# Replacing the broadcast initial cell state by a folded first-step gate bias in both FFN scans

A Trainium2 kernel in raw Bass, reviewed for correctness before it was run.

## The reference

~~~python
import numpy as np
import jax
import jax.numpy as jnp
def _softmax(x, axis=-1):
    return jax.nn.softmax(x, axis=axis)
def _gelu(x):
    return jax.nn.gelu(x, approximate=True)
def _silu(x):
    return jax.nn.silu(x)
def _sigmoid(x):
    return jax.nn.sigmoid(x)
def _layernorm(x, axis=-1, eps=1e-05):
    m = jnp.mean(x, axis=axis, keepdims=True)
    v = jnp.var(x, axis=axis, keepdims=True)
    return (x - m) / jnp.sqrt(v + eps)
def _scatter_add(tgt, idx, src, axis=0):
    return tgt.at[idx].add(src)
def _segment_sum(src, seg, n):
    return jax.ops.segment_sum(src, seg, n)
kernel_name = 'mk_macaron_d1_jaxref_r8_10ed35'
def setup_inputs(seed: int=0):
    np.random.seed(seed)
    _w = jnp.asarray
    def _L0_attn_setup():
        import jax, jax.numpy as jnp
        import numpy as np
        D_MODEL = 128
        BATCH = 8
        SEQ = 256
        LN_EPS = 1e-05
        def _layernorm(z, w, b):
            m = jnp.mean(z, axis=-1, keepdims=True)
            v = jnp.mean(jnp.square(z - m), axis=-1, keepdims=True)
            return (z - m) * jax.lax.rsqrt(v + LN_EPS) * w + b
        def _reference_tuple_inner(x, ln_w, ln_b, tmk, tmv, tmr, decay_w, Wk, Wv, Wr, Wo):
            xn = _layernorm(x, ln_w, ln_b)
            prev = jnp.pad(xn[:, :-1, :], ((0, 0), (1, 0), (0, 0)))
            xk = xn * tmk + prev * (1.0 - tmk)
            xv = xn * tmv + prev * (1.0 - tmv)
            xr = xn * tmr + prev * (1.0 - tmr)
            k = jnp.einsum('btd,ed->bte', xk, Wk)
            v = jnp.einsum('btd,ed->bte', xv, Wv)
            r = jax.nn.sigmoid(jnp.einsum('btd,ed->bte', xr, Wr))
            decay = jax.nn.sigmoid(decay_w)
            kv = (k * v).swapaxes(0, 1)
            def step(S, kv_t):
                S_new = decay * S + kv_t
                return (S_new, S_new)
            S0 = jnp.zeros((x.shape[0], x.shape[2]), x.dtype)
            final_S, S_seq = jax.lax.scan(step, S0, kv)
            S_seq = S_seq.swapaxes(0, 1)
            out = x + r * jnp.einsum('btd,ed->bte', S_seq, Wo)
            return (out, final_S, S_seq)
        key = jax.random.key(seed)
        ks = jax.random.split(key, 8)
        scale = 0.1 / np.sqrt(D_MODEL)
        x = jax.random.normal(ks[0], (BATCH, SEQ, D_MODEL), dtype=jnp.float32)
        return {'x': x, 'ln_w': jnp.ones((D_MODEL,), jnp.float32), 'ln_b': jnp.zeros((D_MODEL,), jnp.float32), 'tmk': jnp.ones((D_MODEL,), jnp.float32) * 0.9, 'tmv': jnp.ones((D_MODEL,), jnp.float32) * 0.9, 'tmr': jnp.ones((D_MODEL,), jnp.float32) * 0.9, 'decay_w': jnp.full((D_MODEL,), -0.5, jnp.float32) + 0.1 * jax.random.normal(ks[1], (D_MODEL,), jnp.float32), 'Wk': scale * jax.random.normal(ks[2], (D_MODEL, D_MODEL), jnp.float32), 'Wv': scale * jax.random.normal(ks[3], (D_MODEL, D_MODEL), jnp.float32), 'Wr': scale * jax.random.normal(ks[4], (D_MODEL, D_MODEL), jnp.float32), 'Wo': scale * jax.random.normal(ks[5], (D_MODEL, D_MODEL), jnp.float32)}
    _L0_attn_in = _L0_attn_setup()
    def _L0_ffn_setup():
        import jax, jax.numpy as jnp
        import numpy as np
        from jax import lax
        T, B, I, M, O = (32, 64, 128, 128, 128)
        def _xavier(key, shape):
            fan_out, fan_in = shape
            limit = float(np.sqrt(6.0 / (fan_in + fan_out)))
            return jax.random.uniform(key, shape, jnp.float32, -limit, limit)
        key = jax.random.key(seed)
        ks = jax.random.split(key, 9)
        x = jax.random.normal(ks[0], (T, B, I), jnp.float32)
        return {'x': x, 'wf': _xavier(ks[1], (M, I)), 'uf': _xavier(ks[2], (M, M)), 'bf': jnp.zeros((M,), jnp.float32), 'wi': _xavier(ks[3], (M, I)), 'ui': _xavier(ks[4], (M, M)), 'bi': jnp.zeros((M,), jnp.float32), 'wc': _xavier(ks[5], (M, I)), 'uc': _xavier(ks[6], (M, M)), 'bc': jnp.zeros((M,), jnp.float32), 'wo': _xavier(ks[7], (O, I)), 'uo': _xavier(ks[8], (O, M)), 'bo': jnp.zeros((O,), jnp.float32), 'in_c': jnp.zeros((M,), jnp.float32)}
    _L0_ffn_in = _L0_ffn_setup()
    _d = {'L0_attn_x': _L0_attn_in['x'], 'L0_attn_ln_w': _L0_attn_in['ln_w'], 'L0_attn_ln_b': _L0_attn_in['ln_b'], 'L0_attn_tmk': _L0_attn_in['tmk'], 'L0_attn_tmv': _L0_attn_in['tmv'], 'L0_attn_tmr': _L0_attn_in['tmr'], 'L0_attn_decay_w': _L0_attn_in['decay_w'], 'L0_attn_Wk': _L0_attn_in['Wk'], 'L0_attn_Wv': _L0_attn_in['Wv'], 'L0_attn_Wr': _L0_attn_in['Wr'], 'L0_attn_Wo': _L0_attn_in['Wo'], 'L0_ffn_wf': _L0_ffn_in['wf'], 'L0_ffn_uf': _L0_ffn_in['uf'], 'L0_ffn_bf': _L0_ffn_in['bf'], 'L0_ffn_wi': _L0_ffn_in['wi'], 'L0_ffn_ui': _L0_ffn_in['ui'], 'L0_ffn_bi': _L0_ffn_in['bi'], 'L0_ffn_wc': _L0_ffn_in['wc'], 'L0_ffn_uc': _L0_ffn_in['uc'], 'L0_ffn_bc': _L0_ffn_in['bc'], 'L0_ffn_wo': _L0_ffn_in['wo'], 'L0_ffn_uo': _L0_ffn_in['uo'], 'L0_ffn_bo': _L0_ffn_in['bo'], 'L0_ffn_in_c': _L0_ffn_in['in_c']}
    _x0 = _d['L0_attn_x']
    _d['L0_attn_x'] = jax.random.normal(jax.random.fold_in(jax.random.key(seed), 1), (8, 512, 128), dtype=_x0.dtype)
    del _x0
    return _d
def reference(L0_attn_x, L0_attn_ln_w, L0_attn_ln_b, L0_attn_tmk, L0_attn_tmv, L0_attn_tmr, L0_attn_decay_w, L0_attn_Wk, L0_attn_Wv, L0_attn_Wr, L0_attn_Wo, L0_ffn_wf, L0_ffn_uf, L0_ffn_bf, L0_ffn_wi, L0_ffn_ui, L0_ffn_bi, L0_ffn_wc, L0_ffn_uc, L0_ffn_bc, L0_ffn_wo, L0_ffn_uo, L0_ffn_bo, L0_ffn_in_c):
    def _L0_attn_ref(x, ln_w, ln_b, tmk, tmv, tmr, decay_w, Wk, Wv, Wr, Wo):
        import jax, jax.numpy as jnp
        import numpy as np
        D_MODEL = 128
        BATCH = 8
        SEQ = 256
        LN_EPS = 1e-05
        def _layernorm(z, w, b):
            m = jnp.mean(z, axis=-1, keepdims=True)
            v = jnp.mean(jnp.square(z - m), axis=-1, keepdims=True)
            return (z - m) * jax.lax.rsqrt(v + LN_EPS) * w + b
        def _reference_tuple_inner(x, ln_w, ln_b, tmk, tmv, tmr, decay_w, Wk, Wv, Wr, Wo):
            xn = _layernorm(x, ln_w, ln_b)
            prev = jnp.pad(xn[:, :-1, :], ((0, 0), (1, 0), (0, 0)))
            xk = xn * tmk + prev * (1.0 - tmk)
            xv = xn * tmv + prev * (1.0 - tmv)
            xr = xn * tmr + prev * (1.0 - tmr)
            k = jnp.einsum('btd,ed->bte', xk, Wk)
            v = jnp.einsum('btd,ed->bte', xv, Wv)
            r = jax.nn.sigmoid(jnp.einsum('btd,ed->bte', xr, Wr))
            decay = jax.nn.sigmoid(decay_w)
            kv = (k * v).swapaxes(0, 1)
            def step(S, kv_t):
                S_new = decay * S + kv_t
                return (S_new, S_new)
            S0 = jnp.zeros((x.shape[0], x.shape[2]), x.dtype)
            final_S, S_seq = jax.lax.scan(step, S0, kv)
            S_seq = S_seq.swapaxes(0, 1)
            out = x + r * jnp.einsum('btd,ed->bte', S_seq, Wo)
            return (out, final_S, S_seq)
        return _reference_tuple_inner(x, ln_w, ln_b, tmk, tmv, tmr, decay_w, Wk, Wv, Wr, Wo)[0]
    def _L0_ffn_ref(x, wf, uf, bf, wi, ui, bi, wc, uc, bc, wo, uo, bo, in_c):
        import jax, jax.numpy as jnp
        import numpy as np
        from jax import lax
        T, B, I, M, O = (32, 64, 128, 128, 128)
        def _xavier(key, shape):
            fan_out, fan_in = shape
            limit = float(np.sqrt(6.0 / (fan_in + fan_out)))
            return jax.random.uniform(key, shape, jnp.float32, -limit, limit)
        batch = x.shape[1]
        c0 = jnp.broadcast_to(in_c, (batch, in_c.shape[0]))
        def step(c, xt):
            ft = jax.nn.sigmoid(xt @ wf.T + c @ uf.T + bf)
            it = jax.nn.sigmoid(xt @ wi.T + c @ ui.T + bi)
            gt = jnp.tanh(xt @ wc.T + c @ uc.T + bc)
            c = ft * c + it * gt
            return (c, None)
        c_final, _ = lax.scan(step, c0, x)
        h = jnp.tanh(jnp.einsum('tbi,oi->tbo', x, wo) + c_final @ uo.T + bo)
        return h
    x = L0_attn_x
    x = x + 0.5 * _L0_ffn_ref(_layernorm(x, axis=-1), L0_ffn_wf, L0_ffn_uf, L0_ffn_bf, L0_ffn_wi, L0_ffn_ui, L0_ffn_bi, L0_ffn_wc, L0_ffn_uc, L0_ffn_bc, L0_ffn_wo, L0_ffn_uo, L0_ffn_bo, L0_ffn_in_c)
    x = x + _L0_attn_ref(_layernorm(x, axis=-1), L0_attn_ln_w, L0_attn_ln_b, L0_attn_tmk, L0_attn_tmv, L0_attn_tmr, L0_attn_decay_w, L0_attn_Wk, L0_attn_Wv, L0_attn_Wr, L0_attn_Wo)
    x = x + 0.5 * _L0_ffn_ref(_layernorm(x, axis=-1), L0_ffn_wf, L0_ffn_uf, L0_ffn_bf, L0_ffn_wi, L0_ffn_ui, L0_ffn_bi, L0_ffn_wc, L0_ffn_uc, L0_ffn_bc, L0_ffn_wo, L0_ffn_uo, L0_ffn_bo, L0_ffn_in_c)
    return x
_drawn_inputs = setup_inputs
def setup_inputs(seed=0):
    import zlib
    import numpy as np
    out = dict(_drawn_inputs(seed))
    spreads = {'L0_attn_ln_w': (1.0, 0.6),
     'L0_attn_ln_b': (0.0, 0.8),
     'L0_attn_tmk': (0.8999999761581421, 0.6),
     'L0_attn_tmv': (0.8999999761581421, 0.6),
     'L0_attn_tmr': (0.8999999761581421, 0.6),
     'L0_ffn_bf': (0.0, 0.8),
     'L0_ffn_bi': (0.0, 0.8),
     'L0_ffn_bc': (0.0, 0.1),
     'L0_ffn_bo': (0.0, 0.1),
     'L0_ffn_in_c': (0.0, 0.8)}
    factors = {'L0_attn_decay_w': 200.0,
     'L0_attn_Wk': 8.0,
     'L0_attn_Wv': 8.0,
     'L0_attn_Wr': 8.0,
     'L0_attn_Wo': 8.0}
    for name, (base, spread) in spreads.items():
        noise = np.random.default_rng([zlib.crc32(name.encode()), seed]).standard_normal(out[name].shape)
        drawn = base * np.exp(spread * noise) if base else spread * noise
        out[name] = jnp.asarray(drawn.astype(out[name].dtype))
    for name, factor in factors.items():
        out[name] = (out[name] * factor).astype(out[name].dtype)
    return out
~~~

## The kernel before

This version passed the check below.

~~~python
from contextlib import ExitStack
import concourse.bass as bass
from concourse import mybir
F32 = mybir.dt.float32
F32R = mybir.dt.float32r
ALU = mybir.AluOpType
ACT = mybir.ActivationFunctionType
P = 128
T = 8
N = 512
NT = N // P
HALF = N // 2
EPS = 1e-5
WEIGHTS = ["wi", "wc", "wf", "wo", "ui", "uc", "uf", "uo", "Wk", "Wv", "Wr", "Wo"]
VECTORS = ["bi", "bc", "bf", "bo", "in_c", "decay_w", "ln_w", "ln_b", "tmk", "tmv", "tmr"]
GATES = 3
def macaron_kernel(nc, x, out, weights, vectors):
    ctx = ExitStack()
    with ctx:
        def sb(name, shape, dt=F32):
            return ctx.enter_context(nc.sbuf_tensor(name, shape, dt))
        def sem(name):
            return ctx.enter_context(nc.semaphore(name))
        X = sb("X", [P, T, NT, P])
        H = sb("H", [P, T, N])
        w_t = sb("w_t", [P, len(WEIGHTS), P])
        wx_hi, wx_lo = sb("wx_hi", [P, 4, P], F32R), sb("wx_lo", [P, 4, P], F32R)
        wc_hi, wc_lo = sb("wc_hi", [P, 4, P], F32R), sb("wc_lo", [P, 4, P], F32R)
        mix = sb("mix", [P, 6, P])
        mix_hi, mix_lo = sb("mix_hi", [P, 6, P], F32R), sb("mix_lo", [P, 6, P], F32R)
        v_cols = sb("v_cols", [P, len(VECTORS)])
        tm_cols = sb("tm_cols", [P, 6])
        decay = sb("decay", [P, 1])
        ident = sb("ident", [P, P])
        minus_half = sb("minus_half", [P, NT])
        bn = sb("bn", [P, 3, 2, NT, 6])
        mv = sb("mv", [P, 3, 2, NT, 2])
        sc = sb("sc", [P, 3, 2, 8, NT])
        y_rows = sb("y_rows", [P, 2, NT, P])
        x_hi, x_lo = sb("x_hi", [P, T, N], F32R), sb("x_lo", [P, T, N], F32R)
        gate = sb("gate", [P, GATES, N])
        ig, fc, c = sb("ig", [P, N]), sb("fc", [P, N]), sb("c", [P, N])
        c_hi, c_lo = sb("c_hi", [P, N], F32R), sb("c_lo", [P, N], F32R)
        x1 = sb("x1", [P, 2, NT, P])
        z_rows = sb("z_rows", [P, 2, NT, P])
        res = sb("res", [P, 2, NT, P])
        a = sb("a", [P, N])
        a_hi, a_lo = sb("a_hi", [P, 2, N + 2], F32R), sb("a_lo", [P, 2, N + 2], F32R)
        k_sb, kv, s_sb = sb("k_sb", [P, N]), sb("kv", [P, N]), sb("s_sb", [P, N])
        r_sb, ro = sb("r_sb", [P, N]), sb("ro", [P, N])
        bank = [ctx.enter_context(nc.psum_tensor(f"bank{i}", [P, N], F32)) for i in range(8)]
        ps_t0 = bank[0:2]
        ps_t = bank[0]
        ps_h = bank[1:5]
        ps_half = [bank[2:5], bank[5:8]]
        ps_k, ps_v, ps_r, ps_o = bank[1], bank[2], bank[3], bank[4]
        ps_gate = bank[5:8]
        ps_last = bank[1:5] + bank[0:1] + bank[5:8]
        S = {}
        def s(name):
            if name not in S:
                S[name] = sem(name)
            return S[name]
        V = {n: v_cols[:, i:i + 1] for i, n in enumerate(VECTORS)}
        gate_bias = [V["bi"], V["bc"], V["bf"]]
        gate_fn = [ACT.Sigmoid, ACT.Tanh, ACT.Sigmoid]
        def wait(eng, name, value):
            if isinstance(value, int) and value <= 0:
                return
            eng.wait_ge(s(name), value)
        def run_slots(eng, slot, first, loop_from, loop_to, last):
            for i in range(first, loop_from):
                slot(i, i % 2)
            if loop_to > loop_from:
                assert (loop_to - loop_from) % 2 == 0 and loop_from % 2 == 0
                if LOOPS:
                    with eng.Fori(loop_from, loop_to - 1, 2) as i:
                        slot(i, 0)
                        slot(i + 1, 1)
                else:
                    for i in range(loop_from, loop_to):
                        slot(i, i % 2)
            for i in range(loop_to, last):
                slot(i, i % 2)
        def y2_tiles(t):
            return (range(NT), range(0)) if not isinstance(t, int) or t < T - 1 else (range(NT // 2), range(NT // 2, NT))
        def flat(tile):
            return tile.rearrange("p n d -> p (n d)")
        block = ctx.enter_context(nc.Block())
        def load_weights(eng, group):
            eng.dma_start(w_t[:, 4 * group:4 * group + 4], weights[:, 4 * group:4 * group + 4]).then_inc(s(f"w{group}_loaded"), 16)
        @block.sync
        def _(sp):
            sp.dma_start(X[:, 0], x[0]).then_inc(s("x0_loaded"), 16)
            load_weights(sp, 0)
            sp.dma_start(X[:, 1], x[1]).then_inc(s("x1_loaded"), 16)
            for t in range(2, T):
                sp.dma_start(X[:, t], x[t]).then_inc(s(f"x{t}_loaded"), 16)
            load_weights(sp, 2)
            for t in range(T):
                sp.wait_ge(s("out_ready"), t + 1)
                sp.dma_start(out[t], X[:, t]).then_inc(s("stored"), 16)
            sp.wait_ge(s("stored"), 16 * T)
        @block.scalar
        def _(act):
            sc_e = nc.scalar
            act.dma_start(v_cols[:], vectors).then_inc(s("v_loaded"), 16)
            load_weights(act, 1)
            def normalise(dst, src, ln, par, scale_at, bias_at, done, tiles=range(NT)):
                for n in tiles:
                    i = sc_e.activation(dst[:, n], src[:, n], ACT.Identity,
                                        scale=sc[:, ln, par, scale_at, n:n + 1], bias=sc[:, ln, par, bias_at, n:n + 1])
                if n == NT - 1 or len(tiles) < NT and done == "y2":
                    i.then_inc(s(done), 1)
            act.wait_ge(s("v_loaded"), 16)
            sc_e.activation(decay[:], V["decay_w"], ACT.Sigmoid).then_inc(s("decay_ready"), 1)
            act.wait_ge(s("w1_loaded"), 16)
            sc_e.activation(flat(wc_hi[:]), flat(w_t[:, 4:8]), ACT.Copy).then_inc(s("wc_hi"), 1)
            def y0(t, par, tiles=range(NT)):
                if isinstance(t, int) and t >= T:
                    return
                wait(act, "sc0", t + 1)
                wait(act, "t0", t - 1)
                normalise(y_rows[:, par], X[:, t], 0, par, 1, 3, "y0", tiles)
            def hi0(t, par):
                if isinstance(t, int) and t >= T:
                    return
                wait(act, "t0", t + 1)
                sc_e.activation(x_hi[:, t], ps_t0[par][:], ACT.Copy).then_inc(s("x0_hi"), 1)
            y0(0, 0)
            hi0(0, 0)
            y0(1, 1)
            def slot0(t, par):
                for hf in range(2):
                    cols = slice(hf * HALF, (hf + 1) * HALF)
                    for g in range(GATES):
                        wait(act, f"gate1_mm{hf}", GATES * t + g + 1)
                        wait(act, f"ig1_{hf}" if g < 2 else f"fc1_{hf}", t)
                        sc_e.activation(gate[:, g, cols], ps_half[hf][g][:, :HALF], gate_fn[g],
                                        bias=gate_bias[g]).then_inc(s(f"gate1_{hf}"), 1)
                    if isinstance(t, int) and t == 0:
                        if hf == 0:
                            hi0(1, 1)
                            y0(2, 0)
                        else:
                            hi0(2, 0)
                            y0(3, 1)
                    else:
                        if hf == 0:
                            hi0(t + 2, par)
                        y0(t + 3, 1 - par, range(2 * hf, 2 * hf + 2))
            run_slots(act, slot0, 0, 2, T - 4, T)
            def tanh1(t):
                wait(act, "h1_mm", t + 1)
                sc_e.activation(H[:, t], ps_h[t % 4][:], ACT.Tanh, bias=V["bo"]).then_inc(s("h1"), 1)
            def z1(t, par):
                wait(act, "sc1", t + 1)
                wait(act, "t1", t - 1)
                normalise(z_rows[:, par], x1[:, par], 1, par, 1, 3, "z1")
            def a1(t, par):
                wait(act, "t1", t + 1)
                wait(act, "a_lo", t)
                wait(act, "r_mm", t - 1)
                ps = ps_t if isinstance(t, int) and t == 0 else ps_r
                sc_e.activation(a[:], ps[:], ACT.Identity, scale=V["ln_w"], bias=V["ln_b"]).then_inc(s("a"), 1)
                sc_e.activation(a_hi[:, par, 2:], ps[:], ACT.Identity, scale=V["ln_w"], bias=V["ln_b"]).then_inc(s("a_hi"), 1)
            for t in range(4):
                tanh1(t)
            z1(0, 0)
            tanh1(4)
            tanh1(5)
            a1(0, 0)
            tanh1(6)
            tanh1(7)
            def slot1(t, par):
                tp, qpar = t - 1, 1 - par
                now = not (isinstance(t, int) and t >= T)
                nxt = not (isinstance(t, int) and t + 1 >= T)
                before = not (isinstance(t, int) and t < 1)
                if now:
                    wait(act, "k_mm", t + 1)
                    wait(act, "kv", t)
                    sc_e.activation(k_sb[:], ps_k[:], ACT.Copy).then_inc(s("k"), 1)
                if nxt:
                    z1(t + 1, qpar)
                if before:
                    wait(act, "sc2", tp + 1)
                    wait(act, "t2", tp - 1)
                    normalise(y_rows[:, qpar], X[:, tp], 2, qpar, 1, 3, "y2", y2_tiles(tp)[0])
                if now:
                    wait(act, "r_mm", t + 1)
                    wait(act, "ro", t)
                    sc_e.activation(r_sb[:], ps_r[:], ACT.Sigmoid).then_inc(s("r"), 1)
                if before:
                    wait(act, "t2", tp + 1)
                    sc_e.activation(x_hi[:, tp], ps_t[:], ACT.Copy).then_inc(s("x2_hi"), 1)
                if nxt:
                    a1(t + 1, qpar)
                if before:
                    for g in range(GATES):
                        wait(act, "gate2_mm", GATES * tp + g + 1)
                        wait(act, "ig2" if g < 2 else "fc2", tp)
                        sc_e.activation(gate[:, g], ps_gate[g][:], gate_fn[g],
                                        bias=gate_bias[g]).then_inc(s("gate2"), 1)
            run_slots(act, slot1, 0, 2, 6, T + 1)
            for t in range(T):
                wait(act, "h2_mm", t + 1)
                sc_e.activation(H[:, t], ps_last[t][:], ACT.Tanh, bias=V["bo"]).then_inc(s("h2"), 1)
        @block.gpsimd
        def _(pool):
            g_e = nc.gpsimd
            g_e.memset(ident[:], 0.0).then_inc(s("pool_init"), 1)
            g_e.memset(minus_half[:], -0.5).then_inc(s("pool_init"), 1)
            pool.wait_ge(s("pool_init"), 2)
            g_e.affine_select(out=ident[:], in_=ident[:], compare_op=ALU.not_equal, fill=1.0,
                              base=0, pattern=[[-1, P]], channel_multiplier=1).then_inc(s("ident_ready"), 1)
            def chain(ops, own, t, done_at):
                for n, op in enumerate(ops):
                    i = op()
                    if n + 1 in done_at:
                        i.then_inc(s(done_at[n + 1]), 1)
                        if n + 1 < len(ops):
                            wait(pool, done_at[n + 1], t + 1)
                    else:
                        i.then_inc(s(own), 1)
                        wait(pool, own, (len(ops) - len(done_at)) * t + n + 1 - sum(d <= n for d in done_at))
            def scalars(ln, t, par, own, done, used):
                mean, var = mv[:, ln, par, :, 0], mv[:, ln, par, :, 1]
                q = [sc[:, ln, par, i] for i in range(8)]
                wait(pool, used, t - 1)
                by, plus = (1.0 + EPS, EPS * EPS) if ln == 1 else (1.0, EPS)
                ops = [
                    lambda: g_e.tensor_scalar(q[0], var, by, plus, ALU.mult, ALU.add),
                    lambda: g_e.tensor_tensor(q[1], q[0], minus_half[:], ALU.pow),
                    lambda: g_e.tensor_scalar(q[2], mean, -1.0, 0.0, ALU.mult, ALU.add),
                    lambda: g_e.tensor_tensor(q[3], q[2], q[1], ALU.mult),
                ]
                if ln == 1:
                    ops += [
                        lambda: g_e.tensor_scalar(q[4], var, 1.0, EPS, ALU.mult, ALU.add),
                        lambda: g_e.tensor_tensor(q[7], q[4], minus_half[:], ALU.pow),
                        lambda: g_e.tensor_tensor(q[6], q[2], q[7], ALU.mult),
                        lambda: g_e.tensor_scalar(q[5], q[7], 1.0, 1.0, ALU.mult, ALU.add),
                    ]
                chain(ops, own, t, {4: done, 8: "sc1b"} if ln == 1 else {4: done})
            def sc0(t, par):
                if isinstance(t, int) and t >= T:
                    return
                wait(pool, "mv0", t + 1)
                scalars(0, t, par, "own0", "sc0", "y0")
            for t in range(4):
                sc0(t, t % 2)
            def mix_part(t):
                if t in (1, 2, 3):
                    j = t - 1
                    for prev in range(2):
                        i = g_e.tensor_scalar(mix[:, 2 * j + prev], w_t[:, 8 + j], tm_cols[:, 2 * j + prev:2 * j + prev + 1],
                                              0.0, ALU.mult, ALU.add)
                    if j == 2:
                        i.then_inc(s("mix_ready"), 1)
                if t == 5:
                    g_e.tensor_scalar(flat(mix_hi[:]), flat(mix[:]), 1.0, 0.0, ALU.mult, ALU.add).then_inc(s("mix_hi"), 1)
                if t == 6:
                    pool.wait_ge(s("mix_hi"), 1)
                    g_e.tensor_tensor(flat(mix_lo[:]), flat(mix[:]), flat(mix_hi[:]).bitcast(F32), ALU.subtract).then_inc(s("mix_lo"), 1)
            pool.wait_ge(s("w2_loaded"), 16)
            pool.wait_ge(s("tm_ready"), 1)
            def slot0(t, par):
                if t == 5:
                    pool.wait_ge(s("mix_ready"), 1)
                for hf in range(2):
                    cols = slice(hf * HALF, (hf + 1) * HALF)
                    wait(pool, f"gate1_{hf}", GATES * t + 2)
                    wait(pool, f"c1_{hf}", t)
                    g_e.tensor_tensor(ig[:, cols], gate[:, 0, cols], gate[:, 1, cols],
                                      ALU.mult).then_inc(s(f"ig1_{hf}"), 1)
                    if hf == (1 if t == 0 else 0):
                        sc0(t + 4, par)
                mix_part(t)
            run_slots(pool, slot0, 0, 2, 2, T)
            def res1(t, par):
                wait(pool, "sc1b", t + 1)
                wait(pool, "x2", t - 1)
                for n in range(NT):
                    i = g_e.tensor_scalar(res[:, par, n], x1[:, par, n], sc[:, 1, par, 5, n:n + 1],
                                          sc[:, 1, par, 6, n:n + 1], ALU.mult, ALU.add)
                i.then_inc(s("res1"), 1)
            def sc1(t, par):
                wait(pool, "mv1", t + 1)
                scalars(1, t, par, "own1", "sc1", "z1")
            sc1(0, 0)
            res1(0, 0)
            sc1(1, 1)
            def slot1(t, par):
                tp, qpar = t - 1, 1 - par
                nxt = not (isinstance(t, int) and t + 1 >= T)
                nxt2 = not (isinstance(t, int) and t + 2 >= T)
                before = not (isinstance(t, int) and t < 1)
                if before:
                    wait(pool, "mv2", tp + 1)
                    scalars(2, tp, qpar, "own2", "sc2", "y2")
                if nxt:
                    res1(t + 1, qpar)
                if nxt2:
                    sc1(t + 2, par)
                if before and not (isinstance(t, int) and tp >= T - 2):
                    wait(pool, "gate2", GATES * tp + 2)
                    wait(pool, "c2", tp)
                    g_e.tensor_tensor(ig[:], gate[:, 0], gate[:, 1], ALU.mult).then_inc(s("ig2"), 1)
            run_slots(pool, slot1, 0, 2, 6, T + 1)
        @block.vector
        def _(dve):
            v_e = nc.vector
            def stats(src, ln, t, par, own, done, used):
                wait(dve, used, t - 1)
                for n in range(NT):
                    i = v_e.bn_stats(bn[:, ln, par, n], src[:, n])
                i.then_inc(s(own), 1)
                wait(dve, own, t + 1)
                for n in range(NT):
                    i = v_e.bn_aggr(mv[:, ln, par, n], bn[:, ln, par, n])
                i.then_inc(s(done), 1)
            def bn_part(src, ln, par, n, own):
                i = v_e.bn_stats(bn[:, ln, par, n], src[:, n])
                if n == NT - 1:
                    i.then_inc(s(own), 1)
            def aggregate_part(ln, par, n, done):
                i = v_e.bn_aggr(mv[:, ln, par, n], bn[:, ln, par, n])
                if n == NT - 1:
                    i.then_inc(s(done), 1)
            def stats0(t, par):
                if isinstance(t, int) and t >= T:
                    return
                wait(dve, f"x{t}_loaded", 16)
                stats(X[:, t], 0, t, par, "bn0", "mv0", "sc0")
            def lo0(t, par):
                if isinstance(t, int) and t >= T:
                    return
                wait(dve, "x0_hi", t + 1)
                v_e.tensor_tensor(x_lo[:, t], ps_t0[par][:], x_hi[:, t].bitcast(F32),
                                  ALU.subtract).then_inc(s("x0_lo"), 1)
            v_e.memset(ig[:], 0.0)
            v_e.memset(a_hi[:, :, 0:2].bitcast(F32), 0.0)
            v_e.memset(a_lo[:, :, 0:2].bitcast(F32), 0.0).then_inc(s("pad_ready"), 1)
            stats0(0, 0)
            stats0(1, 1)
            dve.wait_ge(s("v_loaded"), 16)
            v_e.tensor_copy(c[:], V["in_c"].to_broadcast([P, N])).then_inc(s("c_init"), 1)
            dve.wait_ge(s("c_init"), 1)
            v_e.tensor_copy(c_hi[:], c[:]).then_inc(s("c_init"), 1)
            dve.wait_ge(s("c_init"), 2)
            v_e.tensor_tensor(c_lo[:], c[:], c_hi[:].bitcast(F32), ALU.subtract).then_inc(s("c_init"), 1)
            dve.wait_ge(s("w0_loaded"), 16)
            v_e.tensor_copy(flat(wx_hi[:]), flat(w_t[:, 0:4])).then_inc(s("wx_hi"), 1)
            dve.wait_ge(s("wx_hi"), 1)
            v_e.tensor_tensor(flat(wx_lo[:]), flat(w_t[:, 0:4]), flat(wx_hi[:]).bitcast(F32), ALU.subtract).then_inc(s("wx_ready"), 1)
            dve.wait_ge(s("wc_hi"), 1)
            v_e.tensor_tensor(flat(wc_lo[:]), flat(w_t[:, 4:8]), flat(wc_hi[:]).bitcast(F32), ALU.subtract).then_inc(s("wc_ready"), 1)
            for j, name in enumerate(("tmk", "tmv", "tmr")):
                v_e.tensor_copy(tm_cols[:, 2 * j:2 * j + 1], V[name])
                i = v_e.tensor_scalar(tm_cols[:, 2 * j + 1:2 * j + 2], V[name], -1.0, 1.0, ALU.mult, ALU.add)
            i.then_inc(s("tm_ready"), 1)
            stats0(2, 0)
            lo0(0, 0)
            stats0(3, 1)
            stats0(4, 0)
            def slot0(t, par):
                ahead = not (isinstance(t, int) and t + 5 >= T)
                for hf in range(2):
                    cols = slice(hf * HALF, (hf + 1) * HALF)
                    def between(n):
                        if ahead and hf == 0:
                            bn_part(X[:, t + 5], 0, 1 - par, n, "bn0")
                        elif ahead and n < 2:
                            aggregate_part(0, 1 - par, 2 * n, "mv0")
                            aggregate_part(0, 1 - par, 2 * n + 1, "mv0")
                    if ahead:
                        if hf == 0:
                            wait(dve, f"x{t + 5}_loaded", 16)
                            wait(dve, "sc0", t + 4)
                        else:
                            wait(dve, "bn0", t + 6)
                    wait(dve, f"gate1_{hf}", GATES * (t + 1))
                    v_e.tensor_tensor(fc[:, cols], gate[:, 2, cols], c[:, cols], ALU.mult).then_inc(s(f"fc1_{hf}"), 1)
                    between(0)
                    wait(dve, f"fc1_{hf}", t + 1)
                    wait(dve, f"ig1_{hf}", t + 1)
                    v_e.tensor_tensor(c[:, cols], fc[:, cols], ig[:, cols], ALU.add).then_inc(s(f"c1_{hf}"), 1)
                    between(1)
                    wait(dve, f"c1_{hf}", t + 1)
                    v_e.tensor_copy(c_hi[:, cols], c[:, cols]).then_inc(s(f"c1_hi{hf}"), 1)
                    between(2)
                    wait(dve, f"c1_hi{hf}", t + 1)
                    v_e.tensor_tensor(c_lo[:, cols], c[:, cols], c_hi[:, cols].bitcast(F32),
                                      ALU.subtract).then_inc(s(f"c1_lo{hf}"), 1)
                    between(3)
                    if hf == 0:
                        lo0(1, 1) if isinstance(t, int) and t == 0 else lo0(t + 2, par)
                if isinstance(t, int) and t == 0:
                    lo0(2, 0)
            run_slots(dve, slot0, 0, 2, 2, T)
            def front1(t, par):
                wait(dve, "th", t + 1)
                wait(dve, "res1", t - 1)
                wait(dve, "z1", t - 1)
                v_e.scalar_tensor_tensor(out=flat(x1[:, par]), in0=ps_t[:], scalar=0.5, in1=flat(X[:, t]),
                                         op0=ALU.mult, op1=ALU.add).then_inc(s("x1"), 1)
            def stats1(t, par):
                wait(dve, "x1", t + 1)
                stats(x1[:, par], 1, t, par, "bn1", "mv1", "sc1b")
            def low_a(t, par):
                wait(dve, "a_hi", t + 1)
                wait(dve, "r_mm", t - 1)
                v_e.tensor_tensor(a_lo[:, par, 2:], a[:], a_hi[:, par, 2:].bitcast(F32), ALU.subtract).then_inc(s("a_lo"), 1)
            front1(0, 0)
            stats1(0, 0)
            front1(1, 1)
            stats1(1, 1)
            low_a(0, 0)
            def restart():
                dve.wait_ge(s("h1_mm"), T)
                v_e.tensor_copy(c[:], V["in_c"].to_broadcast([P, N])).then_inc(s("c_init"), 1)
                dve.wait_ge(s("c_init"), 4)
                v_e.tensor_copy(c_hi[:], c[:]).then_inc(s("c_init"), 1)
                dve.wait_ge(s("c_init"), 5)
                v_e.tensor_tensor(c_lo[:], c[:], c_hi[:].bitcast(F32), ALU.subtract).then_inc(s("c_init"), 1)
            def c_new(t):
                wait(dve, "fc2", t + 1)
                wait(dve, "ig2", t + 1)
                v_e.tensor_tensor(c[:], fc[:], ig[:], ALU.add).then_inc(s("c2"), 1)
            def c_high(t):
                wait(dve, "c2", t + 1)
                v_e.tensor_copy(c_hi[:], c[:]).then_inc(s("c2_hi"), 1)
            def c_rest(t):
                wait(dve, "c2_hi", t + 1)
                v_e.tensor_tensor(c_lo[:], c[:], c_hi[:].bitcast(F32), ALU.subtract).then_inc(s("c2_lo"), 1)
            def slot1(t, par):
                tp, qpar = t - 1, 1 - par
                now = not (isinstance(t, int) and t >= T)
                nxt = not (isinstance(t, int) and t + 1 >= T)
                nxt2 = not (isinstance(t, int) and t + 2 >= T)
                before = not (isinstance(t, int) and t < 1)
                before2 = not (isinstance(t, int) and t < 2)
                if before2:
                    c_new(t - 2)
                    if now:
                        c_high(t - 2)
                if now:
                    wait(dve, "k", t + 1)
                    wait(dve, "v_mm", t + 1)
                    v_e.tensor_tensor(kv[:], ps_v[:], k_sb[:], ALU.mult).then_inc(s("kv"), 1)
                    wait(dve, "kv", t + 1)
                    wait(dve, "o_mm", t)
                    v_e.tensor_tensor_scan(s_sb[:], decay[:, 0:1].to_broadcast([P, N]), kv[:], 0.0,
                                           ALU.mult, ALU.add).then_inc(s("scan"), 1)
                    if before2:
                        c_rest(t - 2)
                if nxt2:
                    front1(t + 2, par)
                    stats1(t + 2, par)
                if now:
                    wait(dve, "o_mm", t + 1)
                    wait(dve, "r", t + 1)
                    wait(dve, "t3", t)
                    v_e.tensor_tensor(ro[:], ps_o[:], r_sb[:], ALU.mult).then_inc(s("ro"), 1)
                else:
                    wait(dve, "sc2", T)
                    for n in y2_tiles(tp)[1]:
                        i = v_e.tensor_scalar(y_rows[:, qpar, n], X[:, tp, n], sc[:, 2, qpar, 1, n:n + 1],
                                              sc[:, 2, qpar, 3, n:n + 1], ALU.mult, ALU.add)
                    i.then_inc(s("y2_rest"), 1)
                    c_high(t - 2)
                    c_rest(t - 2)
                if before:
                    wait(dve, "x2_hi", tp + 1)
                    v_e.tensor_tensor(x_lo[:, tp], ps_t[:], x_hi[:, tp].bitcast(F32), ALU.subtract).then_inc(s("x2_lo"), 1)
                if nxt:
                    low_a(t + 1, qpar)
                if now:
                    wait(dve, "t3", t + 1)
                    wait(dve, "res1", t + 1)
                    v_e.tensor_tensor(flat(X[:, t]), ps_o[:], flat(res[:, par]), ALU.add).then_inc(s("x2"), 1)
                    wait(dve, "sc2", t - 1)
                    wait(dve, "x2", t + 1)
                    for n in range(NT):
                        bn_part(X[:, t], 2, par, n, "bn2")
                    wait(dve, "bn2", t + 1)
                    for n in range(NT):
                        aggregate_part(2, par, n, "mv2")
                if isinstance(t, int) and t == 0:
                    restart()
                if before:
                    if isinstance(t, int) and tp >= T - 2:
                        wait(dve, "gate2", GATES * tp + 2)
                        v_e.tensor_tensor(ig[:], gate[:, 0], gate[:, 1], ALU.mult).then_inc(s("ig2"), 1)
                    wait(dve, "gate2", GATES * (tp + 1))
                    v_e.tensor_tensor(fc[:], gate[:, 2], c[:], ALU.mult).then_inc(s("fc2"), 1)
            run_slots(dve, slot1, 0, 2, 6, T + 1)
            c_new(T - 1)
            c_high(T - 1)
            c_rest(T - 1)
            for t in range(T):
                wait(dve, "th2", t + 1)
                v_e.scalar_tensor_tensor(out=flat(X[:, t]), in0=ps_last[t][:], scalar=0.5, in1=flat(X[:, t]),
                                         op0=ALU.mult, op1=ALU.add).then_inc(s("out_ready"), 1)
        @block.tensor
        def _(pe):
            t_e = nc.tensor
            def product3(dst, w_hi, w_lo, r_hi, r_lo, start, stop):
                t_e.matmul(dst, w_hi, r_hi, start=start, stop=False)
                t_e.matmul(dst, w_lo, r_hi, start=False, stop=False)
                return t_e.matmul(dst, w_hi, r_lo, start=False, stop=stop)
            def transpose4(dst, src):
                for n in range(NT):
                    i = t_e.transpose(dst[:, n * P:(n + 1) * P], src[:, n], ident[:])
                return i
            pe.wait_ge(s("ident_ready"), 1)
            def t0(t, par):
                if isinstance(t, int) and t >= T:
                    return
                wait(pe, "y0", t + 1)
                wait(pe, "x0_lo", t - 1)
                transpose4(ps_t0[par], y_rows[:, par]).then_inc(s("t0"), 1)
            pe.wait_ge(s("pad_ready"), 1)
            for n in range(4):
                t_e.matmul(ps_half[1][2][:], ident[:], ig[:], start=True, stop=True)
            t0(0, 0)
            t_e.matmul(ps_half[1][2][:], ident[:], ig[:], start=True, stop=True)
            pe.wait_ge(s("wx_ready"), 1)
            pe.wait_ge(s("wc_ready"), 1)
            pe.wait_ge(s("c_init"), 3)
            def slot0(t, par):
                wait(pe, "x0_lo", t + 1)
                first = isinstance(t, int) and t == 0
                for hf in range(2):
                    cols = slice(hf * HALF, (hf + 1) * HALF)
                    for g in range(GATES):
                        wait(pe, f"gate1_{hf}", GATES * (t - 1) + g + 1 if not isinstance(t, int) or t else 0)
                        product3(ps_half[hf][g][:, :HALF], wx_hi[:, g], wx_lo[:, g], x_hi[:, t, cols], x_lo[:, t, cols],
                                 True, False)
                    wait(pe, f"c1_lo{hf}", t)
                    for g in range(GATES):
                        product3(ps_half[hf][g][:, :HALF], wc_hi[:, g], wc_lo[:, g], c_hi[:, cols], c_lo[:, cols],
                                 False, True).then_inc(s(f"gate1_mm{hf}"), 1)
                    if hf == 0:
                        t0(1, 1) if first else t0(t + 2, par)
                if first:
                    t0(2, 0)
            run_slots(pe, slot0, 0, 2, T - 2, T)
            def out1_x(t):
                wait(pe, "h1", t - 3)
                product3(ps_h[t % 4][:], wx_hi[:, 3], wx_lo[:, 3], x_hi[:, t], x_lo[:, t], True, False)
            def out1_c(t):
                product3(ps_h[t % 4][:], wc_hi[:, 3], wc_lo[:, 3], c_hi[:], c_lo[:], False, True).then_inc(s("h1_mm"), 1)
            def th(t):
                wait(pe, "h1", t + 1)
                if isinstance(t, int) and t < 4:
                    wait(pe, "x1", t)
                    if t == 2:
                        wait(pe, "a_hi", 1)
                else:
                    wait(pe, "x2_lo", t - 3)
                transpose4(ps_t, H[:, t].rearrange("p (n d) -> p n d", n=NT)).then_inc(s("th"), 1)
            pe.wait_ge(s("gate1_0"), GATES * T)
            for t in range(3):
                out1_x(t)
            pe.wait_ge(s("c1_lo0"), T)
            pe.wait_ge(s("c1_lo1"), T)
            out1_c(0)
            out1_c(1)
            th(0)
            out1_c(2)
            th(1)
            for t in range(3, 7):
                out1_x(t)
                out1_c(t)
            def t1(t, par):
                wait(pe, "z1", t + 1)
                if isinstance(t, int) and t == 0:
                    wait(pe, "x1", 2)
                else:
                    wait(pe, "r", t)
                ps = ps_t if isinstance(t, int) and t == 0 else ps_r
                transpose4(ps, z_rows[:, par]).then_inc(s("t1"), 1)
            def mixed(dst, j, par, done):
                row, prev = slice(2, N + 2), slice(1, N + 1)
                product3(dst, mix_hi[:, 2 * j], mix_lo[:, 2 * j], a_hi[:, par, row], a_lo[:, par, row], True, False)
                product3(dst, mix_hi[:, 2 * j + 1], mix_lo[:, 2 * j + 1], a_hi[:, par, prev], a_lo[:, par, prev],
                         False, True).then_inc(s(done), 1)
            t1(0, 0)
            pe.wait_ge(s("pad_ready"), 1)
            pe.wait_ge(s("mix_lo"), 1)
            out1_x(7)
            out1_c(7)
            th(2)
            pe.wait_ge(s("h1"), T)
            def slot1(t, par):
                tp, qpar = t - 1, 1 - par
                now = not (isinstance(t, int) and t >= T)
                nxt = not (isinstance(t, int) and t + 1 >= T)
                nxt2 = not (isinstance(t, int) and t + 2 >= T)
                before = not (isinstance(t, int) and t < 1)
                if now:
                    wait(pe, "a_lo", t + 1)
                    wait(pe, "k", t)
                    mixed(ps_k[:], 0, par, "k_mm")
                    wait(pe, "kv", t)
                    mixed(ps_v[:], 1, par, "v_mm")
                    mixed(ps_r[:], 2, par, "r_mm")
                    if nxt2 and not (isinstance(t, int) and t == 0):
                        th(t + 2)
                    wait(pe, "scan", t + 1)
                    wait(pe, "x2", t)
                    t_e.matmul(ps_o[:], w_t[:, 11], s_sb[:], start=True, stop=True).then_inc(s("o_mm"), 1)
                if before:
                    if not now:
                        for n in range(4):
                            if n == 3:
                                wait(pe, "x2", T)
                            out2_x(n)
                    wait(pe, "y2", tp + 1)
                    if not now:
                        wait(pe, "y2_rest", 1)
                    if nxt2:
                        wait(pe, "x1", t + 3)
                    else:
                        wait(pe, "x2_lo", tp)
                    transpose4(ps_t, y_rows[:, qpar]).then_inc(s("t2"), 1)
                if nxt:
                    t1(t + 1, qpar)
                if before:
                    if isinstance(t, int) and tp == 0:
                        wait(pe, "c_init", 6)
                    wait(pe, "c2_lo", tp)
                    for g in range(GATES):
                        wait(pe, "gate2", GATES * (tp - 1) + g + 1 if not isinstance(t, int) or tp else 0)
                        product3(ps_gate[g][:], wc_hi[:, g], wc_lo[:, g], c_hi[:], c_lo[:], True, False)
                if now:
                    wait(pe, "ro", t + 1)
                    transpose4(ps_o, ro.rearrange("p (n d) -> p n d", n=NT)).then_inc(s("t3"), 1)
                if before:
                    wait(pe, "x2_lo", tp + 1)
                    for g in range(GATES):
                        product3(ps_gate[g][:], wx_hi[:, g], wx_lo[:, g], x_hi[:, tp], x_lo[:, tp], False, True)\
                            .then_inc(s("gate2_mm"), 1)
            def out2_x(t):
                product3(ps_last[t][:], wx_hi[:, 3], wx_lo[:, 3], x_hi[:, t], x_lo[:, t], True, False)
            run_slots(pe, slot1, 0, 2, 6, T + 1)
            out2_x(4)
            for g in range(GATES):
                wait(pe, "gate2", GATES * (T - 1) + g + 1)
                out2_x(5 + g)
            def out2_c(t, parts):
                if 0 in parts:
                    t_e.matmul(ps_last[t][:], wc_hi[:, 3], c_hi[:], start=False, stop=False)
                    t_e.matmul(ps_last[t][:], wc_lo[:, 3], c_hi[:], start=False, stop=False)
                if 1 in parts:
                    t_e.matmul(ps_last[t][:], wc_hi[:, 3], c_lo[:], start=False, stop=True).then_inc(s("h2_mm"), 1)
            pe.wait_ge(s("c2_hi"), T)
            out2_c(0, [0])
            out2_c(1, [0])
            pe.wait_ge(s("c2_lo"), T)
            out2_c(0, [1])
            out2_c(1, [1])
            for t in range(T):
                if t + 2 < T:
                    out2_c(t + 2, [0, 1])
                wait(pe, "h2", t + 1)
                transpose4(ps_last[t], H[:, t].rearrange("p (n d) -> p n d", n=NT)).then_inc(s("th2"), 1)
LOOPS = False
_WEIGHTS = {"wi": "L0_ffn_wi", "wc": "L0_ffn_wc", "wf": "L0_ffn_wf", "wo": "L0_ffn_wo",
            "ui": "L0_ffn_ui", "uc": "L0_ffn_uc", "uf": "L0_ffn_uf", "uo": "L0_ffn_uo",
            "Wk": "L0_attn_Wk", "Wv": "L0_attn_Wv", "Wr": "L0_attn_Wr", "Wo": "L0_attn_Wo"}
_VECTORS = {"bi": "L0_ffn_bi", "bc": "L0_ffn_bc", "bf": "L0_ffn_bf", "bo": "L0_ffn_bo", "in_c": "L0_ffn_in_c",
            "decay_w": "L0_attn_decay_w", "ln_w": "L0_attn_ln_w", "ln_b": "L0_attn_ln_b",
            "tmk": "L0_attn_tmk", "tmv": "L0_attn_tmv", "tmr": "L0_attn_tmr"}
def kernel(**inputs):
    import numpy as np
    import concourse.bacc as bacc
    from concourse.bass_utils import run_bass_kernel_spmd
    nc = bacc.Bacc("TRN2", target_bir_lowering=False, num_devices=1)
    arrays = {}
    def dram(name, array):
        arrays[name] = np.ascontiguousarray(array)
        return nc.dram_tensor(name, arrays[name].shape, mybir.dt.from_np(arrays[name].dtype), kind="ExternalInput").ap()
    x = dram("x", inputs["L0_attn_x"].reshape(T, NT, P, P).transpose(0, 2, 1, 3))
    weights = dram("weights", np.stack([inputs[_WEIGHTS[k]] for k in WEIGHTS]).transpose(2, 0, 1))
    vectors = dram("vectors", np.stack([inputs[_VECTORS[k]] for k in VECTORS], axis=1))
    out = nc.dram_tensor("out", (T, P, NT, P), F32, kind="ExternalOutput").ap()
    macaron_kernel(nc, x, out, weights, vectors)
    r = run_bass_kernel_spmd(nc, [arrays], core_ids=[0])
    return np.ascontiguousarray(r.results[0]["out"].transpose(0, 2, 1, 3)).reshape(T, N, P)
~~~

## The change

At the first step of each recurrent scan, every column holds the same state `in_c`, so the recurrent product is one vector per gate. The change computes `U @ in_c` once with three one-column matmuls and adds the gate biases into `start_bias`. That vector is the activation bias at step 0 of both scans. The broadcast set-up of `c`, `c_hi` and `c_lo`, the `restart` before the second scan, and the step-0 recurrent matmuls all go away, and the step-0 forget product multiplies by the `in_c` column directly.

~~~diff
--- before.py
+++ after.py
@@ -30,8 +30,9 @@
         mix_hi, mix_lo = sb("mix_hi", [P, 6, P], F32R), sb("mix_lo", [P, 6, P], F32R)
         v_cols = sb("v_cols", [P, len(VECTORS)])
         tm_cols = sb("tm_cols", [P, 6])
         decay = sb("decay", [P, 1])
+        start_bias = sb("start_bias", [P, GATES])
         ident = sb("ident", [P, P])
         minus_half = sb("minus_half", [P, NT])
         bn = sb("bn", [P, 3, 2, NT, 6])
         mv = sb("mv", [P, 3, 2, NT, 2])
@@ -62,8 +63,10 @@
                 S[name] = sem(name)
             return S[name]
         V = {n: v_cols[:, i:i + 1] for i, n in enumerate(VECTORS)}
         gate_bias = [V["bi"], V["bc"], V["bf"]]
+        def bias(t, g):
+            return start_bias[:, g:g + 1] if isinstance(t, int) and t == 0 else gate_bias[g]
         gate_fn = [ACT.Sigmoid, ACT.Tanh, ACT.Sigmoid]
         def wait(eng, name, value):
             if isinstance(value, int) and value <= 0:
                 return
@@ -129,16 +132,17 @@
                 sc_e.activation(x_hi[:, t], ps_t0[par][:], ACT.Copy).then_inc(s("x0_hi"), 1)
             y0(0, 0)
             hi0(0, 0)
             y0(1, 1)
+            act.wait_ge(s("start_bias"), 1)
             def slot0(t, par):
                 for hf in range(2):
                     cols = slice(hf * HALF, (hf + 1) * HALF)
                     for g in range(GATES):
                         wait(act, f"gate1_mm{hf}", GATES * t + g + 1)
                         wait(act, f"ig1_{hf}" if g < 2 else f"fc1_{hf}", t)
                         sc_e.activation(gate[:, g, cols], ps_half[hf][g][:, :HALF], gate_fn[g],
-                                        bias=gate_bias[g]).then_inc(s(f"gate1_{hf}"), 1)
+                                        bias=bias(t, g)).then_inc(s(f"gate1_{hf}"), 1)
                     if isinstance(t, int) and t == 0:
                         if hf == 0:
                             hi0(1, 1)
                             y0(2, 0)
@@ -200,9 +204,9 @@
                     for g in range(GATES):
                         wait(act, "gate2_mm", GATES * tp + g + 1)
                         wait(act, "ig2" if g < 2 else "fc2", tp)
                         sc_e.activation(gate[:, g], ps_gate[g][:], gate_fn[g],
-                                        bias=gate_bias[g]).then_inc(s("gate2"), 1)
+                                        bias=bias(tp, g)).then_inc(s("gate2"), 1)
             run_slots(act, slot1, 0, 2, 6, T + 1)
             for t in range(T):
                 wait(act, "h2_mm", t + 1)
                 sc_e.activation(H[:, t], ps_last[t][:], ACT.Tanh, bias=V["bo"]).then_inc(s("h2"), 1)
@@ -344,13 +348,8 @@
             v_e.memset(a_lo[:, :, 0:2].bitcast(F32), 0.0).then_inc(s("pad_ready"), 1)
             stats0(0, 0)
             stats0(1, 1)
             dve.wait_ge(s("v_loaded"), 16)
-            v_e.tensor_copy(c[:], V["in_c"].to_broadcast([P, N])).then_inc(s("c_init"), 1)
-            dve.wait_ge(s("c_init"), 1)
-            v_e.tensor_copy(c_hi[:], c[:]).then_inc(s("c_init"), 1)
-            dve.wait_ge(s("c_init"), 2)
-            v_e.tensor_tensor(c_lo[:], c[:], c_hi[:].bitcast(F32), ALU.subtract).then_inc(s("c_init"), 1)
             dve.wait_ge(s("w0_loaded"), 16)
             v_e.tensor_copy(flat(wx_hi[:]), flat(w_t[:, 0:4])).then_inc(s("wx_hi"), 1)
             dve.wait_ge(s("wx_hi"), 1)
             v_e.tensor_tensor(flat(wx_lo[:]), flat(w_t[:, 0:4]), flat(wx_hi[:]).bitcast(F32), ALU.subtract).then_inc(s("wx_ready"), 1)
@@ -360,11 +359,17 @@
                 v_e.tensor_copy(tm_cols[:, 2 * j:2 * j + 1], V[name])
                 i = v_e.tensor_scalar(tm_cols[:, 2 * j + 1:2 * j + 2], V[name], -1.0, 1.0, ALU.mult, ALU.add)
             i.then_inc(s("tm_ready"), 1)
             stats0(2, 0)
+            dve.wait_ge(s("start_mm"), 1)
+            v_e.tensor_tensor(start_bias[:], ps_t0[1][:, 0:GATES], v_cols[:, 0:GATES], ALU.add).then_inc(s("start_bias"), 1)
             lo0(0, 0)
             stats0(3, 1)
             stats0(4, 0)
+            def forget(t, cols):
+                if isinstance(t, int) and t == 0:
+                    return v_e.tensor_scalar(fc[:, cols], gate[:, 2, cols], V["in_c"], 0.0, ALU.mult, ALU.add)
+                return v_e.tensor_tensor(fc[:, cols], gate[:, 2, cols], c[:, cols], ALU.mult)
             def slot0(t, par):
                 ahead = not (isinstance(t, int) and t + 5 >= T)
                 for hf in range(2):
                     cols = slice(hf * HALF, (hf + 1) * HALF)
@@ -380,9 +385,9 @@
                             wait(dve, "sc0", t + 4)
                         else:
                             wait(dve, "bn0", t + 6)
                     wait(dve, f"gate1_{hf}", GATES * (t + 1))
-                    v_e.tensor_tensor(fc[:, cols], gate[:, 2, cols], c[:, cols], ALU.mult).then_inc(s(f"fc1_{hf}"), 1)
+                    forget(t, cols).then_inc(s(f"fc1_{hf}"), 1)
                     between(0)
                     wait(dve, f"fc1_{hf}", t + 1)
                     wait(dve, f"ig1_{hf}", t + 1)
                     v_e.tensor_tensor(c[:, cols], fc[:, cols], ig[:, cols], ALU.add).then_inc(s(f"c1_{hf}"), 1)
@@ -416,15 +421,8 @@
             stats1(0, 0)
             front1(1, 1)
             stats1(1, 1)
             low_a(0, 0)
-            def restart():
-                dve.wait_ge(s("h1_mm"), T)
-                v_e.tensor_copy(c[:], V["in_c"].to_broadcast([P, N])).then_inc(s("c_init"), 1)
-                dve.wait_ge(s("c_init"), 4)
-                v_e.tensor_copy(c_hi[:], c[:]).then_inc(s("c_init"), 1)
-                dve.wait_ge(s("c_init"), 5)
-                v_e.tensor_tensor(c_lo[:], c[:], c_hi[:].bitcast(F32), ALU.subtract).then_inc(s("c_init"), 1)
             def c_new(t):
                 wait(dve, "fc2", t + 1)
                 wait(dve, "ig2", t + 1)
                 v_e.tensor_tensor(c[:], fc[:], ig[:], ALU.add).then_inc(s("c2"), 1)
@@ -486,16 +484,14 @@
                         bn_part(X[:, t], 2, par, n, "bn2")
                     wait(dve, "bn2", t + 1)
                     for n in range(NT):
                         aggregate_part(2, par, n, "mv2")
-                if isinstance(t, int) and t == 0:
-                    restart()
                 if before:
                     if isinstance(t, int) and tp >= T - 2:
                         wait(dve, "gate2", GATES * tp + 2)
                         v_e.tensor_tensor(ig[:], gate[:, 0], gate[:, 1], ALU.mult).then_inc(s("ig2"), 1)
                     wait(dve, "gate2", GATES * (tp + 1))
-                    v_e.tensor_tensor(fc[:], gate[:, 2], c[:], ALU.mult).then_inc(s("fc2"), 1)
+                    forget(tp, slice(0, N)).then_inc(s("fc2"), 1)
             run_slots(dve, slot1, 0, 2, 6, T + 1)
             c_new(T - 1)
             c_high(T - 1)
             c_rest(T - 1)
@@ -519,34 +515,42 @@
                 if isinstance(t, int) and t >= T:
                     return
                 wait(pe, "y0", t + 1)
                 wait(pe, "x0_lo", t - 1)
+                if isinstance(t, int) and t == 1:
+                    wait(pe, "start_bias", 1)
                 transpose4(ps_t0[par], y_rows[:, par]).then_inc(s("t0"), 1)
             pe.wait_ge(s("pad_ready"), 1)
             for n in range(4):
                 t_e.matmul(ps_half[1][2][:], ident[:], ig[:], start=True, stop=True)
             t0(0, 0)
+            pe.wait_ge(s("w1_loaded"), 16)
+            pe.wait_ge(s("v_loaded"), 16)
+            for g in range(GATES):
+                i = t_e.matmul(ps_t0[1][:, g:g + 1], w_t[:, 4 + g], V["in_c"], start=True, stop=True)
+            i.then_inc(s("start_mm"), 1)
             t_e.matmul(ps_half[1][2][:], ident[:], ig[:], start=True, stop=True)
             pe.wait_ge(s("wx_ready"), 1)
-            pe.wait_ge(s("wc_ready"), 1)
-            pe.wait_ge(s("c_init"), 3)
             def slot0(t, par):
                 wait(pe, "x0_lo", t + 1)
                 first = isinstance(t, int) and t == 0
                 for hf in range(2):
                     cols = slice(hf * HALF, (hf + 1) * HALF)
                     for g in range(GATES):
                         wait(pe, f"gate1_{hf}", GATES * (t - 1) + g + 1 if not isinstance(t, int) or t else 0)
-                        product3(ps_half[hf][g][:, :HALF], wx_hi[:, g], wx_lo[:, g], x_hi[:, t, cols], x_lo[:, t, cols],
-                                 True, False)
+                        i = product3(ps_half[hf][g][:, :HALF], wx_hi[:, g], wx_lo[:, g], x_hi[:, t, cols], x_lo[:, t, cols],
+                                     True, first)
+                        if first:
+                            i.then_inc(s(f"gate1_mm{hf}"), 1)
                     wait(pe, f"c1_lo{hf}", t)
-                    for g in range(GATES):
+                    for g in range(0 if first else GATES):
                         product3(ps_half[hf][g][:, :HALF], wc_hi[:, g], wc_lo[:, g], c_hi[:, cols], c_lo[:, cols],
                                  False, True).then_inc(s(f"gate1_mm{hf}"), 1)
                     if hf == 0:
                         t0(1, 1) if first else t0(t + 2, par)
                 if first:
                     t0(2, 0)
+                    pe.wait_ge(s("wc_ready"), 1)
             run_slots(pe, slot0, 0, 2, T - 2, T)
             def out1_x(t):
                 wait(pe, "h1", t - 3)
                 product3(ps_h[t % 4][:], wx_hi[:, 3], wx_lo[:, 3], x_hi[:, t], x_lo[:, t], True, False)
@@ -628,21 +632,20 @@
                     transpose4(ps_t, y_rows[:, qpar]).then_inc(s("t2"), 1)
                 if nxt:
                     t1(t + 1, qpar)
                 if before:
-                    if isinstance(t, int) and tp == 0:
-                        wait(pe, "c_init", 6)
                     wait(pe, "c2_lo", tp)
-                    for g in range(GATES):
+                    for g in range(0 if isinstance(t, int) and tp == 0 else GATES):
                         wait(pe, "gate2", GATES * (tp - 1) + g + 1 if not isinstance(t, int) or tp else 0)
                         product3(ps_gate[g][:], wc_hi[:, g], wc_lo[:, g], c_hi[:], c_lo[:], True, False)
                 if now:
                     wait(pe, "ro", t + 1)
                     transpose4(ps_o, ro.rearrange("p (n d) -> p n d", n=NT)).then_inc(s("t3"), 1)
                 if before:
                     wait(pe, "x2_lo", tp + 1)
                     for g in range(GATES):
-                        product3(ps_gate[g][:], wx_hi[:, g], wx_lo[:, g], x_hi[:, tp], x_lo[:, tp], False, True)\
+                        product3(ps_gate[g][:], wx_hi[:, g], wx_lo[:, g], x_hi[:, tp], x_lo[:, tp],
+                                 isinstance(t, int) and tp == 0, True)\
                             .then_inc(s("gate2_mm"), 1)
             def out2_x(t):
                 product3(ps_last[t][:], wx_hi[:, 3], wx_lo[:, 3], x_hi[:, t], x_lo[:, t], True, False)
             run_slots(pe, slot1, 0, 2, 6, T + 1)
~~~

## The check

The check is the build for the chip, then a run in the instruction-level simulator with its race detector on. The run must end, and the outputs must be finite and agree with the reference within bounds. The ways it can end:

A. it passes
B. a data race: two accesses to the same memory (SBUF, PSUM or DRAM) that nothing orders, a PSUM bank conflict among them
C. a semaphore race: a wait that different increments can meet, or an increment or clear that is not ordered with a wait and can change what the wait sees
D. deadlock or hang: instructions wait on each other for ever, whether the build finds the cycle, the simulator stops, or the run times out
E. NaN or inf turns up in an output or on the way
F. wrong values: finite, but they differ from the reference by more than the check allows
G. a read of memory that was never written or still holds another tile's data, or an access out of bounds
H. the build refuses the kernel: no space, an operand or instruction that the hardware rules do not allow, or a check of the builder such as low-precision accumulation
I. the chip stops the program with an error

## The review, before the run

**Layout of the new product.** `weights` is stacked and transposed by `(2, 0, 1)`, so `w_t[:, 4 + g]` holds `U[e, d]` with `d` on partitions. The matmul therefore gives `U @ in_c`. Slots 4, 5, 6 are `ui, uc, uf`, and `v_cols[:, 0:GATES]` is `bi, bc, bf`. Both match the gate order. Operands are plain fp32, as in the existing `w_t[:, 11]` product.

**PSUM bank 1.** Three one-column matmuls with `start=True` write columns 0 to 2 of `ps_t0[1]`. As the Trainium skill's PSUM page states, a starting matmul clears written-bits over the bank but not the data. Each column is a complete group, so the earlier columns survive.
- VectorE reads after `dve.wait_ge(s("start_mm"), 1)`, which is incremented on the last of the three.
- The next writer is `t0(1, 1)`, which now waits for `start_bias` ≥ 1.
- Between the two, TensorE touches only banks 7 and 2 to 4, so no bank conflict arises.

**Inputs of the new matmuls.** TensorE waits `w1_loaded` ≥ 16 and `v_loaded` ≥ 16 before reading `w_t` and `v_cols`.

**Start-up deadlock.** `start_bias` needs `start_mm`, which needs `t0(0, 0)`, then `y0` ≥ 1, `sc0` ≥ 1 and `mv0` ≥ 1. On VectorE, `stats0(0..2)`, `wx_ready`, `wc_ready` and `tm_ready` all precede the wait. ScalarE reaches its `start_bias` wait only after `wc_hi`, `y0(0,0)`, `hi0(0,0)` and `y0(1,1)`. None of those needs `start_bias`. Pool's `sc0(3)` needs `mv0` ≥ 4, which follows once VectorE continues. There is no cycle.

**Counts.** In slot 0 of the first scan, each half increments `gate1_mm{hf}` three times from the x products, and the c loop is `range(0)`. Later trips increment three times from the c products, so the total is 24 per half against waits of `3t + g + 1`. `gate2_mm` still gets three per trip. No wait on `c_init` remains.

**Accumulation flags.** First-scan step 0 is `True, first`, a closed group per bank. Second-scan step 0 starts on the x product because the c product is skipped. Later steps start on c and continue on x.

**Uninitialised state.** `c` is first written by the `fc + ig` add at step 0. `forget(0, ...)` reads `V["in_c"]` after `v_loaded`. On TensorE, `c_hi` and `c_lo` are first read at t = 1, after `c1_lo{hf}` ≥ 1. The moved `wc_ready` wait at the end of slot 0 precedes the first use of `wc_hi` and `wc_lo`.

**Least trusted place: the removed `restart`.** Its `h1_mm` ≥ T wait protected `c_hi` and `c_lo` from being overwritten while `out1_c(7)` read them. Now the first overwrite is `c_high(0)` in VectorE slot 2.
- TensorE passes `wait_ge(s("h1"), T)` before `slot1(0)`, and ScalarE's `tanh1(7)` needs `h1_mm` ≥ 8.
- VectorE in `slot1(0)` waits `k` ≥ 1 and `v_mm` ≥ 1, both issued after `out1_c(7)` finished. The order holds transitively.
- `c` and `c_lo` from the last step of the first scan are ordered by `c1_lo` ≥ T on TensorE, then `th` in `front1(0, 0)`.
- `x_lo[:, 0]` in slot 1 is ordered through `x2_hi`, since ScalarE had already seen `h1_mm` ≥ 8.

**Gate banks in the second scan.** Banks 5 to 7 are rewritten at tp = 0 with no direct `gate2` wait, as before. ScalarE's last first-scan reads are covered because `c1_lo1` ≥ 8 implies `gate1_1` ≥ 24.

**Early gate reads at step 0.** ScalarE reads bank 2 after `gate1_mm0` ≥ 1 while TensorE writes bank 3. Reuse at t = 1 waits `gate1_0` ≥ g + 1.

**Same-engine hazards and build.** `forget` writes `fc`, and the add waits `fc1` or `fc2`. `tensor_scalar` with one pointer and one immediate is already used on Pool. The new tile takes 12 bytes per partition, and the change adds one semaphore net.

**Numerics.** The fp32 recurrent vector is at least as accurate as the split product. `start_bias` is never overwritten, so the second scan reuses it safely.

Chances: A 91%, B 3%, C 1%, D 1%, E 0.5%, F 1%, G 0.5%, H 1.5%, I 0.5%.
Forecast: A

## The result

The version passed the check.

## Which parts matter

Each of these was run through the same check:

- the change without its part at lines 140 to 352 (from `bias=gate_bias[g]).then_inc(s(f"gate1_{hf}"), 1)`) of the kernel before: gave wrong values ("output 0 (8, 512, 128): relative error 3.075e-02 (under 2e-2 is asked for); farthest at (3, 310, 50): -0.958179771900177 for -1.7550256252288818")
- the change without its part at lines 420 to 497 (from `def restart():`) of the kernel before: deadlocked ("DeadlockException: Deadlock detected! / simulate(): machine quiescent with 8 timeline(s) still parked — deadlock: /   core 0 I-1322: parked on SemWait { wait: SyncWait { sync_type: semaphore, id: 190, ant_name: Some("c_init"), wait_mode: sem_ge_imm, wait_value: Some(4), wait_reg: None }, receive_overhead_ns: 7 }")
- the change without its part at lines 523 to 542 (from `transpose4(ps_t0[par], y_rows[:, par]).then_inc(s("t0"), 1)`) of the kernel before: deadlocked ("DeadlockException: Deadlock detected! / simulate(): machine quiescent with 7 timeline(s) still parked — deadlock: /   core 0 I-100: parked on SemWait { wait: SyncWait { sync_type: semaphore, id: 120, ant_name: Some("start_bias"), wait_mode: sem_ge_imm, wait_value: Some(1), wait_reg: None }, receive_overhead_ns: 4 }")

## Why

**The bias carries the skipped product.** TensorE no longer issues the recurrent matmuls at step 0 of either scan. `start_bias` must supply `U @ in_c` plus the gate bias, through `bias(t, g)` in the first scan and `bias(tp, g)` in the second. A run decides this. With the part at lines 140 to 352 left out, both activations fall back to `gate_bias[g]` while the matmuls stay skipped. That gave wrong values, relative error 3.075e-02. The part also holds the removed `c` set-up, and the two scans are not separated.

**The start-up chain is acyclic.** ScalarE issues `y0(0, 0)`, `hi0(0, 0)` and `y0(1, 1)` before `act.wait_ge(s("start_bias"), 1)`. VectorE issues `stats0(0..2)` and the weight splits before `dve.wait_ge(s("start_mm"), 1)`, and increments `start_bias` after it. TensorE increments `start_mm` after `t0(0, 0)`, whose needs are all met by then.

With lines 523 to 542 left out, nothing increments `start_mm`. VectorE cannot pass its wait, so its later increment never comes. ScalarE's wait, now the only one on `start_bias`, is the one the tool names. By the code, the restored TensorE wait for `c_init` ≥ 3 cannot be met either.

**The set-up and `restart` go together.** With lines 420 to 497 left out, `restart` stays on VectorE while the three earlier increments of `c_init` are gone. Its own first copy raises the count to 1. The next instruction waits for 4, and the two other increments stand after that wait. No other engine increments it, so the count is unreachable; the tool names `c_init` with value 4.

**`c_hi` and `c_lo` are not overwritten early.** The removed `restart` waited for `h1_mm` ≥ T. The first overwrite is now `c_high(0)`, behind `c_new(0)`, which waits for `fc2` and `ig2`. Those need `gate2`, which needs `gate2_mm`, which TensorE issues after `pe.wait_ge(s("h1"), T)`. That count needs `tanh1(7)`, hence `out1_c(7)` finished. Without some order of this kind, the overwrite would race with that read.

**Bank 1.** VectorE reads columns 0 to 2 after `start_mm`; the next writer, `t0(1, 1)`, waits for `start_bias` ≥ 1. TensorE's `slot0(0)` also waits for `x0_lo` ≥ 1 first, and `lo0(0, 0)` follows the `start_bias` add on VectorE. The explicit wait may therefore be redundant; not run without it. By the Trainium skill's page "PSUM — Partial Sum Buffer", a starting matmul clears the written-bits of its bank but keeps the data, so three closed one-column groups can share the bank.

**Flags and counts.** At step 0 of the first scan the x product is issued with `True, first` and increments `gate1_mm{hf}` three times; the c loop is `range(0)`. Without that increment ScalarE would wait for ever. Keeping the c loop would read unwritten `c_hi`. In the second scan `isinstance(t, int) and tp == 0` starts the x product. `False` there would add onto what the first scan left in banks 5 to 7. None of these three slips was run alone.

**Not settled.** The passing version's own error is not printed. Dropping the term from both scans gave only 3.075e-02 against 2e-2, so a smaller value fault could stay below the bound. The `t0(1, 1)` wait, the moved `wc_ready` wait and the second-scan start flag were not removed singly. No timing is shown.

## On a chip

The Trainium skill's page "ScalarE: Activation LUTs" says Sigmoid and Tanh are table approximations with ULP budgets. Agreement within 2e-2 on a chip is still to be measured. Nothing shown runs the one-column fp32 matmuls on a chip. The order around bank 1 rests on semaphores in the code.

## The review in hindsight

The forecast was right. A central step was following the removed `restart` to its hidden duty. The review named it "Least trusted place", saw that its `h1_mm` wait had protected `c_hi` and `c_lo`, and replaced it by TensorE's `h1` ≥ T wait and the later `k` and `v_mm` waits. That chain holds; the one through `fc2`, `ig2` and `gate2_mm` is more direct, because `c_new(0)` waits on it itself. The start-up trace and the counts per trip also stand, and nothing in the left-out runs speaks against them.

One step lacked support: "The fp32 recurrent vector is at least as accurate as the split product." No line, page or run shown compares the two. The review also did not note that `wait(pe, "x0_lo", t + 1)` in `slot0(0)` already comes before `t0(1, 1)`, so the bank 1 order may not hang on the new wait alone.

## What to carry to other kernels

When an initialisation is removed, list every wait it contained and every count it fed. The run that kept `restart` but lost the earlier `c_init` increments stopped at a count of 4 that could no longer be reached. When a product is folded into a bias, check that every step that skips the product uses the new bias: the run without that part gave wrong values, and by only about one and a half times the bound.
